# A change to a kernel

A Trainium2 kernel in raw Bass. Each change is traced through the code before it is run; then its result is given, and at the end why.

## The inputs

From the reference program:

~~~python
kernel_name = 'mk_dlrm_tower_d1_rec_r8_f508f8'
~~~

The reference program's inputs, by name, type and shape:

~~~text
r_dense_features: float32 [512, 128]
ids: int32 [512, 26]
tbl_0: float32 [12500, 128]
tbl_1: float32 [1000, 128]
tbl_2: float32 [12500, 128]
tbl_3: float32 [125000, 128]
tbl_4: float32 [12500, 128]
tbl_5: float32 [12500, 128]
tbl_6: float32 [12500, 128]
tbl_7: float32 [1000, 128]
tbl_8: float32 [12500, 128]
tbl_9: float32 [1250, 128]
tbl_10: float32 [1000, 128]
tbl_11: float32 [12500, 128]
tbl_12: float32 [12500, 128]
tbl_13: float32 [1000, 128]
tbl_14: float32 [1000, 128]
tbl_15: float32 [1000, 128]
tbl_16: float32 [1250, 128]
tbl_17: float32 [1000, 128]
tbl_18: float32 [1250, 128]
tbl_19: float32 [12500, 128]
tbl_20: float32 [1000, 128]
tbl_21: float32 [1000, 128]
tbl_22: float32 [1250, 128]
tbl_23: float32 [1000, 128]
tbl_24: float32 [1000, 128]
tbl_25: float32 [1000, 128]
W_top1: float32 [607, 512]
b_top1: float32 [512]
W_top2: float32 [512, 256]
b_top2: float32 [256]
W_top3: float32 [256, 1]
~~~

## The kernel

This version passes the check below.

~~~python
import concourse.bass as bass
from concourse import mybir
from contextlib import ExitStack
P = 128
BATCH = 512
TILES = BATCH // P
DIM = 128
TABLES = 26
FEATURES = TABLES + 1
H1, H2 = 512, 256
ROWS = [12500, 1000, 12500, 125000, 12500, 12500, 12500, 1000, 12500, 1250, 1000, 12500, 12500,
        1000, 1000, 1000, 1250, 1000, 1250, 12500, 1000, 1000, 1250, 1000, 1000, 1000]
ONEHOT = [15, 20, 21, 22, 23, 24, 25]
OH_PARTS = 125
OH_PARTS_MAIN = 112
KEPT_RUNS = [(16, 1, 0), (21, 6, 1)]
MAX_CHUNKS = 10
PIECE = MAX_CHUNKS // 2
RAW_SLOTS = 3
PIECE_SLOTS = 2
OH_SLOTS = 3
GROUPS = [[17, 18, 19, 20], [12, 13, 14, 15], [8, 9, 10, 11], [4, 5, 6, 7], [0, 1, 2, 3]]
GPT = len(GROUPS)
GATHER_SLOTS = 3
SPG = 4
QUAD = 32
MOVING = FEATURES + 1
HALF_GROUPS = P // SPG // 2
GSTRIDE = 128
KT = (FEATURES + 3) // 4
ET_SLOTS = TILES - 1
NK = [min(KT, FEATURES - KT * q) for q in range(4)]
BIAS_ROW = 3 * QUAD + FEATURES
DENSE2 = DIM + FEATURES * TABLES // 2
def chunks(i):
    return ROWS[ONEHOT[i]] // OH_PARTS
def pair_row(g):
    return DIM + g * TABLES - g * (g - 1) // 2
def build(nc, dense, ids, tables, w1, b1, w2, b2, w3, out):
    fp32, f32r, i32 = mybir.dt.float32, mybir.dt.float32r, mybir.dt.int32
    ALU, ACT = mybir.AluOpType, mybir.ActivationFunctionType
    NOH = len(ONEHOT)
    PIECES = 2 * NOH
    NGROUPS = GPT * TILES
    first_chunk = [sum(chunks(j) for j in range(i)) for i in range(NOH + 1)]
    ctx = ExitStack()
    with ctx:
        def sb(name, shape, dt=fp32):
            return ctx.enter_context(nc.sbuf_tensor(name, shape, dt))
        def ps(name, shape, dt=fp32):
            return ctx.enter_context(nc.psum_tensor(name, shape, dt))
        def sem(name):
            return ctx.enter_context(nc.semaphore(name))
        ident = sb("ident", [P, P])
        ids_i = sb("ids_i", [P, TILES, TABLES], i32)
        ids_f = sb("ids_f", [P, TILES, TABLES])
        ids_bc = sb("ids_bc", [P, 2, BATCH], mybir.dt.float16)
        rowid = {c: sb(f"rowid{c}", [P, c]) for c in sorted({chunks(i) for i in range(NOH)})}
        dense_sb = sb("dense_sb", [P, TILES, DIM])
        gathered = sb("gathered", [P, GATHER_SLOTS, 4, DIM])
        et_hi = sb("et_hi", [P, ET_SLOTS, P * QUAD], f32r)
        et_lo = sb("et_lo", [P, ET_SLOTS, P * MOVING], f32r)
        keep_hi = sb("keep_hi", [P, NOH, P], f32r)
        keep_lo = sb("keep_lo", [P, NOH, P], f32r)
        tab_raw = sb("tab_raw", [P, RAW_SLOTS, PIECE * DIM])
        tab_hi = sb("tab_hi", [P, PIECE_SLOTS, PIECE * DIM], f32r)
        tab_lo = sb("tab_lo", [P, PIECE_SLOTS, PIECE * DIM], f32r)
        onehot = sb("onehot", [P, OH_SLOTS, BATCH], f32r)
        dense_hi = sb("dense_hi", [P, 2, P], f32r)
        dense_lo = sb("dense_lo", [P, 2, P], f32r)
        w_raw = sb("w_raw", [P, KT, H1])
        w1_hi = sb("w1_hi", [P, KT + 1, H1], f32r)
        w1_lo = sb("w1_lo", [P, KT + 1, H1], f32r)
        w2_hi = sb("w2_hi", [P, H1 // P, H2], f32r)
        w2_lo = sb("w2_lo", [P, H1 // P, H2], f32r)
        w3_bc = sb("w3_bc", [P, H2])
        b2_row = sb("b2_row", [1, H2])
        ones_row = sb("ones_row", [1, P])
        g_raw = sb("g_raw", [P, KT, P])
        g_hi = sb("g_hi", [P, KT, P], f32r)
        g_lo = sb("g_lo", [P, KT, P], f32r)
        h1_sb = sb("h1_sb", [P, H1])
        h1t_hi = sb("h1t_hi", [P, H1 // P, P], f32r)
        h1t_lo = sb("h1t_lo", [P, H1 // P, P], f32r)
        y = sb("y", [P, TILES])
        gram_ps = ps("gram_ps", [P, 4 * 512])
        trans_ps = ps("trans_ps", [P, 2, 512])
        mlp_ps = ps("mlp_ps", [P, H1])
        misc_ps = ps("misc_ps", [P, 512])
        ids_in = sem("ids_in")
        dense_in = sem("dense_in")
        tab_in = [sem(f"tab_in{s}") for s in range(RAW_SLOTS)]
        pairs_in = sem("pairs_in")
        w1_dense_in = sem("w1_dense_in")
        w2_in = sem("w2_in")
        small_in = sem("small_in")
        gather_in = [sem(f"gather_in{s}") for s in range(GATHER_SLOTS)]
        ident_zero = sem("ident_zero")
        pool_consts = sem("pool_consts")
        dve_consts = sem("dve_consts")
        ids_f_ready = sem("ids_f_ready")
        ids_ps_ready = sem("ids_ps_ready")
        ids_bc_ready = sem("ids_bc_ready")
        tab_hi_ready = sem("tab_hi_ready")
        tab_lo_ready = sem("tab_lo_ready")
        onehot_ready = sem("onehot_ready")
        chunk_done = sem("chunk_done")
        oh_done = sem("oh_done")
        oh_copied = sem("oh_copied")
        kept_hi_back = sem("kept_hi_back")
        kept_lo_back = sem("kept_lo_back")
        w_sum_ready = sem("w_sum_ready")
        w_hi_ready = sem("w_hi_ready")
        w_lo_ready = sem("w_lo_ready")
        trans_ready = sem("trans_ready")
        trans_hi_done = sem("trans_hi_done")
        trans_lo_done = sem("trans_lo_done")
        gram_ready = sem("gram_ready")
        moved_act = sem("moved_act")
        moved_dve = sem("moved_dve")
        g_hi_ready = sem("g_hi_ready")
        g_lo_ready = sem("g_lo_ready")
        h1_ready = sem("h1_ready")
        h1_relu = sem("h1_relu")
        h1t_ready = sem("h1t_ready")
        h1t_hi_ready = sem("h1t_hi_ready")
        h1t_lo_ready = sem("h1t_lo_ready")
        h2_ready = sem("h2_ready")
        y_ready = sem("y_ready")
        y_out = sem("y_out")
        def f32(ap):
            return ap.bitcast(fp32)
        def et_cols(et, t, f0, n):
            return et[:, t % ET_SLOTS, :].rearrange("p (n f) -> p f n", n=P)[:, f0:f0 + n, :]
        def et_feature(et, f):
            return et[:, :, :].rearrange("p t (n f) -> p t n f", n=P)[:, :, :, f]
        def et_stationary(t, j):
            return et_hi[:, t % ET_SLOTS, j * P:(j + 1) * P]
        def gram_block(s, q, nk):
            v = gram_ps[QUAD * s:QUAD * s + FEATURES, :].rearrange("p (j c) -> p c j", c=GSTRIDE)
            c0 = s * MOVING + KT * q
            return v[:, c0:c0 + nk, :]
        def g_block(s, q, nk, h):
            v = g_raw[QUAD * q:QUAD * q + FEATURES, 0:nk, :].rearrange("p k (j s) -> p k s j", s=SPG)
            return v[:, :, s, h * HALF_GROUPS:(h + 1) * HALF_GROUPS]
        pair_loads = [(w_raw[BIAS_ROW:BIAS_ROW + 1, KT - 1, :], b1.rearrange("(a n) -> a n", a=1))]
        for g in range(FEATURES - 1):
            n, r = FEATURES - 1 - g, pair_row(g)
            q, k = divmod(g, KT)
            pair_loads.append((w_raw[QUAD * q + g + 1:QUAD * q + FEATURES, k, :], w1[r:r + n, :]))
            q, k = divmod(g + 1, KT)
            n = NK[q] - k
            pair_loads.append((w_raw[QUAD * q + g:QUAD * q + g + 1, k:k + n, :],
                               w1[r:r + n, :].rearrange("(a k) n -> a k n", a=1)))
            if q < 3:
                r, m = r + n, 3 - q
                pair_loads.append((w_raw[QUAD * (q + 1) + g::QUAD, :, :],
                                   w1[r:r + m * KT, :].rearrange("(a k) n -> a k n", k=KT)))
        STAGE_DENSE, STAGE_W2 = KT, KT + 1
        NSTAGES = KT + 2
        w2_raw = w_raw[:, 2:4, :].rearrange("p a n -> p (a n)").rearrange("p (c n) -> p c n", n=H2)
        block = ctx.enter_context(nc.Block())
        @block.sync
        def _(sp):
            sp.dma_start(ids_i[:, :, :], ids.rearrange("(p t) s -> p t s", t=TILES)).then_inc(ids_in, 16)
            def load_piece(n):
                i, h = n // 2, n % 2
                c = chunks(i) // 2
                if n >= RAW_SLOTS:
                    sp.wait_ge(tab_lo_ready, n - RAW_SLOTS + 1)
                src = tables[ONEHOT[i]].rearrange("(p c) d -> p (c d)", p=OH_PARTS)
                src = src[:, h * c * DIM:(h + 1) * c * DIM]
                for a, b in ((0, OH_PARTS_MAIN), (OH_PARTS_MAIN, OH_PARTS)):
                    sp.dma_start(tab_raw[a:b, n % RAW_SLOTS, 0:c * DIM], src[a:b, :])\
                      .then_inc(tab_in[n % RAW_SLOTS], 16)
            for n in range(RAW_SLOTS):
                load_piece(n)
            sp.dma_start(dense_sb[:, :, :], dense.rearrange("(p t) d -> p t d", t=TILES)).then_inc(dense_in, 16)
            sp.dma_start(w3_bc[:, :], w3.rearrange("a b -> (a b)").partition_broadcast(P)).then_inc(small_in, 16)
            sp.dma_start(b2_row[:, :], b2.rearrange("(a n) -> a n", a=1)).then_inc(small_in, 16)
            sp.wait_ge(dve_consts, 1)
            per_piece = -(-len(pair_loads) // (PIECES - RAW_SLOTS - 1))
            for n in range(RAW_SLOTS, PIECES + 1):
                for dst, src in pair_loads[(n - RAW_SLOTS) * per_piece:(n - RAW_SLOTS + 1) * per_piece]:
                    sp.dma_start(dst, src).then_inc(pairs_in, 16)
                if n < PIECES:
                    load_piece(n)
            sp.wait_ge(w_lo_ready, 2)
            sp.dma_start(w_raw[:, 0, :], w1[0:DIM, :]).then_inc(w1_dense_in, 16)
            sp.dma_start(w_raw[:, 1, :], w1[DENSE2:DENSE2 + DIM, :]).then_inc(w1_dense_in, 16)
            sp.wait_ge(w_lo_ready, 4)
            sp.dma_start(w2_raw, w2.rearrange("(c p) n -> p c n", p=P)).then_inc(w2_in, 16)
            sp.wait_ge(y_ready, TILES)
            sp.dma_start(out.rearrange("(p t) a -> p (t a)", t=TILES), y[:, :]).then_inc(y_out, 16)
            sp.wait_ge(y_out, 16)
        @block.gpsimd
        def _(pool):
            pool.memset(ident[:, :], 0.0).then_inc(ident_zero, 1)
            pool.memset(g_raw[:, KT - 1, :], 0.0).then_inc(ident_zero, 1)
            for c, r in rowid.items():
                pool.iota(r[:, :], pattern=[[1, c]], base=0, channel_multiplier=c,
                          allow_small_or_imprecise_dtypes=True).then_inc(pool_consts, 1)
            pool.wait_ge(ident_zero, 2)
            pool.affine_select(out=ident[:, :], in_=ident[:, :], compare_op=ALU.not_equal, fill=1.0, base=0,
                               pattern=[[-1, P]], channel_multiplier=1).then_inc(pool_consts, 1)
            pool.affine_select(out=g_raw[:, KT - 1, :], in_=g_raw[:, KT - 1, :], compare_op=ALU.not_equal,
                               fill=0.5, base=-BIAS_ROW, pattern=[[0, P]], channel_multiplier=1)\
                .then_inc(pool_consts, 1)
            pool.wait_ge(ids_in, 16)
            for n in range(NGROUPS):
                t, fs = n // GPT, GROUPS[n % GPT]
                if n >= GATHER_SLOTS:
                    pool.wait_ge(trans_ready, n - GATHER_SLOTS + 1)
                for f in fs:
                    if f > 0:
                        pool.indirect_dma_start(
                            out=gathered[:, n % GATHER_SLOTS, f - fs[0], :], out_offset=None, in_=tables[f - 1],
                            in_offset=bass.IndirectOffsetOnAxis(ap=ids_i[:, t, f - 1:f], axis=0),
                        ).then_inc(gather_in[n % GATHER_SLOTS], 16)
        CONSTS = len(rowid) + 2
        gather_need, gather_count = [], [0] * GATHER_SLOTS
        for n in range(NGROUPS):
            gather_count[n % GATHER_SLOTS] += 16 * sum(f > 0 for f in GROUPS[n % GPT])
            gather_need.append(gather_count[n % GATHER_SLOTS])
        order = []
        for i in range(NOH):
            order += [("ids", i + 1)] if i + 1 < NOH else []
            order += [("piece", 2 * i), ("piece", 2 * i + 1), ("group", i)]
        order += [("gram", 0, 0), ("weights", 0), ("weights", 1), ("group", 7), ("gram", 0, 1), ("weights", 2),
                  ("weights", 3), ("weights", 4), ("weights", 5), ("weights", 6), ("kept",), ("group", 8),
                  ("weights", STAGE_DENSE), ("weights", STAGE_W2), ("mlp1", 0), ("group", 9),
                  ("gram", 1, 0), ("mlp2", 0), ("group", 10), ("gram", 1, 1), ("group", 11), ("mlp1", 1),
                  ("mlp2", 1), ("group", 12), ("group", 13), ("group", 14),
                  ("gram", 2, 0), ("gram", 2, 1), ("group", 15), ("mlp1", 2), ("group", 16), ("mlp2", 2),
                  ("group", 17), ("group", 18), ("group", 19), ("gram", 3, 0), ("gram", 3, 1),
                  ("mlp1", 3), ("mlp2", 3)]
        @block.tensor
        def _(pe):
            def broadcast_ids(i):
                if i == 0:
                    pe.wait_ge(ids_f_ready, 1)
                    pe.wait_ge(pool_consts, CONSTS)
                else:
                    pe.wait_ge(ids_bc_ready, i)
                for t in range(TILES):
                    s = ONEHOT[i]
                    last = nc.tensor.transpose(misc_ps[:, t * P:(t + 1) * P],
                                               ids_f[:, t, s:s + 1].broadcast_to([P, P]), ident[:, :])
                last.then_inc(ids_ps_ready, 1)
            def piece(n):
                i, h = n // 2, n % 2
                C = chunks(i)
                bank = (i % 2) * 1024
                if h == 0 and i >= 2:
                    pe.wait_ge(oh_copied, i - 1)
                pe.wait_ge(tab_lo_ready, n + 1)
                for c in range(h * C // 2, (h + 1) * C // 2):
                    x = first_chunk[i] + c
                    pe.wait_ge(onehot_ready, x + 1)
                    cc = c - h * C // 2
                    for part, src in enumerate((tab_hi, tab_lo)):
                        last = nc.tensor.matmul(gram_ps[:, bank + part * 512:bank + (part + 1) * 512],
                                                src[0:OH_PARTS, n % PIECE_SLOTS, cc * DIM:(cc + 1) * DIM],
                                                onehot[0:OH_PARTS, x % OH_SLOTS, :],
                                                start=(c == 0), stop=(c == C - 1))
                    last.then_inc(chunk_done, 1)
            def group(n):
                t, fs = n // GPT, GROUPS[n % GPT]
                if n == 0:
                    pe.wait_ge(dense_in, 16)
                if n >= 2:
                    pe.wait_ge(trans_lo_done, n - 1)
                pe.wait_ge(gather_in[n % GATHER_SLOTS], gather_need[n])
                for a, f in enumerate(fs):
                    src = gathered[:, n % GATHER_SLOTS, a, :] if f > 0 else dense_sb[:, t, :]
                    last = nc.tensor.transpose(trans_ps[:, n % 2, a * P:(a + 1) * P], src, ident[:, :])
                last.then_inc(trans_ready, 1)
            def gram(t, h):
                if (t, h) == (0, 0):
                    pe.wait_ge(oh_copied, NOH)
                    pe.wait_ge(dve_consts, 2)
                else:
                    pe.wait_ge(moved_act, 2 * t + h)
                    pe.wait_ge(moved_dve, 2 * t + h)
                if h == 0:
                    pe.wait_ge(trans_lo_done, GPT * (t + 1))
                if t == TILES - 1 and h == 0:
                    pe.wait_ge(kept_hi_back, 1)
                    pe.wait_ge(kept_lo_back, 1)
                for jj in range(HALF_GROUPS):
                    j = h * HALF_GROUPS + jj
                    dst = gram_ps[:, jj * GSTRIDE:jj * GSTRIDE + SPG * MOVING]
                    his = et_stationary(t, j).rearrange("p (s f) -> p s f", f=QUAD)[:, :, 0:MOVING]
                    los = et_lo[:, t % ET_SLOTS, j * SPG * MOVING:(j + 1) * SPG * MOVING]
                    nc.tensor.matmul(dst.rearrange("p (s f) -> p s f", f=MOVING), et_stationary(t, j), his,
                                     start=True, stop=False)
                    last = nc.tensor.matmul(dst, et_stationary(t, j), los, start=False, stop=True)
                last.then_inc(gram_ready, 1)
            def mlp1(t):
                if t == 0:
                    pe.wait_ge(w_lo_ready, NSTAGES)
                else:
                    pe.wait_ge(y_ready, t)
                parts = [(dense_hi[:, t % 2, :], dense_lo[:, t % 2, :], KT)]
                parts += [(g_hi[:, k, :], g_lo[:, k, :], k) for k in range(KT)]
                for n, (hi, lo, k) in enumerate(parts):
                    if n == 1:
                        pe.wait_ge(g_lo_ready, t + 1)
                    nc.tensor.matmul(mlp_ps[:, :], hi, w1_hi[:, k, :], start=(n == 0), stop=False)
                    nc.tensor.matmul(mlp_ps[:, :], hi, w1_lo[:, k, :], start=False, stop=False)
                    last = nc.tensor.matmul(mlp_ps[:, :], lo, w1_hi[:, k, :], start=False, stop=(n == KT))
                last.then_inc(h1_ready, 1)
            def mlp2(t):
                if t == 0:
                    pe.wait_ge(ids_bc_ready, NOH)
                    pe.wait_ge(small_in, 32)
                else:
                    pe.wait_ge(h1t_lo_ready, t)
                pe.wait_ge(h1_relu, t + 1)
                for c in range(H1 // P):
                    last = nc.tensor.transpose(misc_ps[:, c * P:(c + 1) * P], h1_sb[:, c * P:(c + 1) * P], ident[:, :])
                last.then_inc(h1t_ready, 1)
                h2_ps = mlp_ps[:, 0:H2]
                nc.tensor.matmul(h2_ps, ones_row[:, :], b2_row[:, :], start=True, stop=False)
                pe.wait_ge(h1t_lo_ready, t + 1)
                for c in range(H1 // P):
                    nc.tensor.matmul(h2_ps, h1t_hi[:, c, :], w2_hi[:, c, :], start=False, stop=False)
                    nc.tensor.matmul(h2_ps, h1t_hi[:, c, :], w2_lo[:, c, :], start=False, stop=False)
                    last = nc.tensor.matmul(h2_ps, h1t_lo[:, c, :], w2_hi[:, c, :], start=False,
                                            stop=(c == H1 // P - 1))
                last.then_inc(h2_ready, 1)
            steps = {"ids": broadcast_ids, "piece": piece, "group": group, "gram": gram, "mlp1": mlp1, "mlp2": mlp2}
            broadcast_ids(0)
            for kind, *at in order:
                if kind in steps:
                    steps[kind](*at)
        @block.scalar
        def _(act):
            def broadcast_ids(i):
                act.wait_ge(ids_ps_ready, i + 1)
                if i >= 2:
                    act.wait_ge(onehot_ready, first_chunk[i - 1])
                nc.scalar.activation(ids_bc[:, i % 2, :], misc_ps[:, :], ACT.Copy).then_inc(ids_bc_ready, 1)
            def split_piece(n):
                c = chunks(n // 2) // 2
                act.wait_ge(tab_in[n % RAW_SLOTS], 32 * (n // RAW_SLOTS + 1))
                if n >= PIECE_SLOTS:
                    m = n - PIECE_SLOTS
                    act.wait_ge(chunk_done, first_chunk[m // 2] + (m % 2 + 1) * chunks(m // 2) // 2)
                nc.scalar.activation(tab_hi[0:OH_PARTS, n % PIECE_SLOTS, 0:c * DIM],
                                     tab_raw[0:OH_PARTS, n % RAW_SLOTS, 0:c * DIM], ACT.Copy)\
                  .then_inc(tab_hi_ready, 1)
            def copy_onehot(i):
                f = ONEHOT[i] + 1
                act.wait_ge(chunk_done, first_chunk[i + 1])
                for n, (et, keep, scale) in enumerate(((et_hi, keep_hi, 0.5), (et_lo, keep_lo, 1.0))):
                    bank = gram_ps[:, (i % 2) * 1024 + n * 512:(i % 2) * 1024 + (n + 1) * 512]
                    nc.scalar.activation(et_feature(et, f),
                                         bank[:, 0:ET_SLOTS * P].rearrange("p (t n) -> p t n", n=P), ACT.Copy,
                                         scale=scale)
                    last = nc.scalar.activation(keep[:, i, :], bank[:, ET_SLOTS * P:], ACT.Copy, scale=scale)
                last.then_inc(oh_copied, 1)
            def piece(n):
                if n + 1 < PIECES:
                    split_piece(n + 1)
                if n % 2 == 1:
                    copy_onehot(n // 2)
            def group(n):
                t, fs = n // GPT, GROUPS[n % GPT]
                act.wait_ge(trans_ready, n + 1)
                if fs[0] == 0:
                    if t >= 2:
                        act.wait_ge(h1_ready, t - 1)
                    nc.scalar.activation(dense_hi[:, t % 2, :], trans_ps[:, n % 2, 0:P], ACT.Copy)
                nc.scalar.activation(et_cols(et_hi, t, fs[0], len(fs)),
                                     trans_ps[:, n % 2, 0:len(fs) * P].rearrange("p (f n) -> p f n", n=P), ACT.Copy,
                                     scale=0.5).then_inc(trans_hi_done, 1)
            def weights(w):
                if w < KT:
                    act.wait_ge(pairs_in, 16 * len(pair_loads))
                    src, dst, scale = w_raw[:, w, :], w1_hi[:, w, :], 2.0
                elif w == STAGE_DENSE:
                    act.wait_ge(w_sum_ready, 1)
                    src, dst, scale = w_raw[:, 0, :], w1_hi[:, KT, :], 1.0
                else:
                    act.wait_ge(w2_in, 16)
                    src, dst, scale = w2_raw, w2_hi[:, :, :], 1.0
                nc.scalar.activation(dst, src, ACT.Copy, scale=scale).then_inc(w_hi_ready, 1)
            def gram(t, h):
                act.wait_ge(gram_ready, 2 * t + h + 1)
                if t == 0 and h == 0:
                    act.wait_ge(dve_consts, 3)
                elif h == 0:
                    act.wait_ge(g_lo_ready, t)
                for s in (0, 1):
                    for q in range(4):
                        last = nc.scalar.activation(g_block(s, q, NK[q], h), gram_block(s, q, NK[q]), ACT.Copy)
                last.then_inc(moved_act, 1)
                if h == 1:
                    act.wait_ge(pool_consts, CONSTS)
                    act.wait_ge(moved_act, 2 * t + 2)
                    act.wait_ge(moved_dve, 2 * t + 2)
                    if t > 0:
                        act.wait_ge(h1_ready, t)
                    nc.scalar.activation(g_hi[:, :, :], g_raw[:, :, :], ACT.Copy).then_inc(g_hi_ready, 1)
            def mlp1(t):
                act.wait_ge(h1_ready, t + 1)
                if t > 0:
                    act.wait_ge(h1t_ready, t)
                nc.scalar.activation(h1_sb[:, :], mlp_ps[:, :], ACT.Relu).then_inc(h1_relu, 1)
            def mlp2(t):
                act.wait_ge(h1t_ready, t + 1)
                if t > 0:
                    act.wait_ge(h2_ready, t)
                nc.scalar.activation(h1t_hi[:, :, :], misc_ps[:, :].rearrange("p (c n) -> p c n", n=P), ACT.Copy)\
                  .then_inc(h1t_hi_ready, 1)
            def kept():
                act.wait_ge(gram_ready, 2)
                for f0, n, i0 in KEPT_RUNS:
                    last = nc.scalar.activation(et_cols(et_hi, TILES - 1, f0, n), f32(keep_hi[:, i0:i0 + n, :]),
                                                ACT.Copy)
                last.then_inc(kept_hi_back, 1)
            steps = {"ids": broadcast_ids, "piece": piece, "group": group, "weights": weights, "gram": gram,
                     "mlp1": mlp1, "mlp2": mlp2, "kept": kept}
            broadcast_ids(0)
            split_piece(0)
            for kind, *at in order:
                steps[kind](*at)
        @block.vector
        def _(dve):
            def split_piece(n):
                c = chunks(n // 2) // 2
                dve.wait_ge(tab_hi_ready, n + 1)
                nc.vector.tensor_tensor(tab_lo[0:OH_PARTS, n % PIECE_SLOTS, 0:c * DIM],
                                        tab_raw[0:OH_PARTS, n % RAW_SLOTS, 0:c * DIM],
                                        f32(tab_hi[0:OH_PARTS, n % PIECE_SLOTS, 0:c * DIM]), ALU.subtract)\
                  .then_inc(tab_lo_ready, 1)
            def onehots(i, h):
                if h == 0:
                    dve.wait_ge(ids_bc_ready, i + 1)
                C = chunks(i)
                for c in range(h * C // 2, (h + 1) * C // 2):
                    x = first_chunk[i] + c
                    if x >= OH_SLOTS:
                        dve.wait_ge(chunk_done, x - OH_SLOTS + 1)
                    nc.vector.tensor_scalar(onehot[0:OH_PARTS, x % OH_SLOTS, :], ids_bc[0:OH_PARTS, i % 2, :],
                                            rowid[C][0:OH_PARTS, c:c + 1], None, ALU.is_equal)\
                      .then_inc(onehot_ready, 1)
            def piece(n):
                if n + 1 < PIECES:
                    split_piece(n + 1)
                    onehots((n + 1) // 2, (n + 1) % 2)
            def group(n):
                t, fs = n // GPT, GROUPS[n % GPT]
                dve.wait_ge(trans_hi_done, n + 1)
                if fs[0] == 0:
                    if t >= 2:
                        dve.wait_ge(h1_ready, t - 1)
                    nc.vector.tensor_tensor(dense_lo[:, t % 2, :], trans_ps[:, n % 2, 0:P],
                                            f32(dense_hi[:, t % 2, :]), ALU.subtract)
                nc.vector.scalar_tensor_tensor(
                    out=et_cols(et_lo, t, fs[0], len(fs)), in0=f32(et_cols(et_hi, t, fs[0], len(fs))), scalar=-2.0,
                    in1=trans_ps[:, n % 2, 0:len(fs) * P].rearrange("p (f n) -> p f n", n=P),
                    op0=ALU.mult, op1=ALU.add).then_inc(trans_lo_done, 1)
            def weights(w):
                if w == STAGE_DENSE:
                    dve.wait_ge(w1_dense_in, 32)
                    nc.vector.tensor_tensor(w_raw[:, 0, :], w_raw[:, 0, :], w_raw[:, 1, :], ALU.add)\
                      .then_inc(w_sum_ready, 1)
                dve.wait_ge(w_hi_ready, w + 1)
                if w < KT:
                    src, hi, lo, scale = w_raw[:, w, :], w1_hi[:, w, :], w1_lo[:, w, :], 2.0
                elif w == STAGE_DENSE:
                    src, hi, lo, scale = w_raw[:, 0, :], w1_hi[:, KT, :], w1_lo[:, KT, :], 1.0
                else:
                    src, hi, lo, scale = w2_raw, w2_hi[:, :, :], w2_lo[:, :, :], 1.0
                nc.vector.scalar_tensor_tensor(out=lo, in0=src, scalar=scale, in1=f32(hi), op0=ALU.mult,
                                               op1=ALU.subtract).then_inc(w_lo_ready, 1)
            def gram(t, h):
                dve.wait_ge(gram_ready, 2 * t + h + 1)
                if t > 0 and h == 0:
                    dve.wait_ge(g_hi_ready, t)
                for s in (2, 3):
                    for q in range(4):
                        last = nc.vector.tensor_copy(g_block(s, q, NK[q], h), gram_block(s, q, NK[q]))
                last.then_inc(moved_dve, 1)
                if h == 1:
                    dve.wait_ge(moved_dve, 2 * t + 2)
                    dve.wait_ge(g_hi_ready, t + 1)
                    nc.vector.tensor_tensor(g_lo[:, :, :], g_raw[:, :, :], f32(g_hi[:, :, :]), ALU.subtract)\
                      .then_inc(g_lo_ready, 1)
            def mlp2(t):
                dve.wait_ge(h1t_hi_ready, t + 1)
                nc.vector.tensor_tensor(h1t_lo[:, :, :], misc_ps[:, :].rearrange("p (c n) -> p c n", n=P),
                                        f32(h1t_hi[:, :, :]), ALU.subtract).then_inc(h1t_lo_ready, 1)
                dve.wait_ge(h2_ready, t + 1)
                if t == 0:
                    dve.wait_ge(small_in, 32)
                nc.vector.scalar_tensor_tensor(out=mlp_ps[:, H2:2 * H2], in0=mlp_ps[:, 0:H2], scalar=0.0, in1=w3_bc[:, :],
                                               op0=ALU.max, op1=ALU.mult, accum_out=y[:, t:t + 1])\
                  .then_inc(y_ready, 1)
            nc.vector.memset(w_raw[:, :, :], 0.0).then_inc(dve_consts, 1)
            dve.wait_ge(ids_in, 16)
            nc.vector.tensor_copy(ids_f[:, :, :], ids_i[:, :, :]).then_inc(ids_f_ready, 1)
            for et, f in ((et_hi, QUAD), (et_lo, MOVING)):
                nc.vector.memset(f32(et[:, :, :]).rearrange("p t (n f) -> p (t n) f", f=f)[:, :, FEATURES:], 0.0)
            nc.vector.memset(ones_row[:, :], 1.0).then_inc(dve_consts, 1)
            nc.vector.memset(g_raw[:, 0:KT - 1, :], 0.0).then_inc(dve_consts, 1)
            def kept():
                dve.wait_ge(gram_ready, 2)
                dve.wait_ge(oh_copied, NOH)
                for f0, n, i0 in KEPT_RUNS:
                    last = nc.vector.tensor_copy(et_cols(et_lo, TILES - 1, f0, n), f32(keep_lo[:, i0:i0 + n, :]))
                last.then_inc(kept_lo_back, 1)
            steps = {"piece": piece, "group": group, "weights": weights, "gram": gram, "mlp2": mlp2, "kept": kept}
            dve.wait_ge(pool_consts, CONSTS)
            split_piece(0)
            onehots(0, 0)
            for kind, *at in order:
                if kind in steps:
                    steps[kind](*at)
def kernel(**inputs):
    import numpy as _np
    import concourse.bacc as _bacc
    from concourse import mybir as _mybir
    from concourse.bass_utils import run_bass_kernel_spmd as _run
    nc = _bacc.Bacc("TRN2", target_bir_lowering=False, num_devices=1)
    arrays, aps = {}, {}
    for name, value in inputs.items():
        a = _np.ascontiguousarray(value)
        arrays[f"in_{name}"] = a
        aps[name] = nc.dram_tensor(f"in_{name}", a.shape, _mybir.dt.from_np(a.dtype), kind="ExternalInput").ap()
    out = nc.dram_tensor("out_y", (BATCH, 1), _mybir.dt.float32, kind="ExternalOutput").ap()
    build(nc, aps["r_dense_features"], aps["ids"], [aps[f"tbl_{s}"] for s in range(TABLES)],
          aps["W_top1"], aps["b_top1"], aps["W_top2"], aps["b_top2"], aps["W_top3"], out)
    return _run(nc, [arrays], core_ids=[0]).results[0]["out_y"]
~~~

## The check

Each version is built for the chip and then run in the instruction-level simulator with its race detector on. The run must end, and the outputs must be finite and agree with the reference within bounds. A version can fail by a data race, a semaphore race, a deadlock, NaN or inf, wrong values, a read of memory that it has not written, or a refusal by the build. The simulator fills memory that was never written with NaN and refuses most reads of bytes that still belong to an earlier tile. The race detector takes semaphore waits and drains, with what follows from them, as order. Queue order serves between TensorE's matmuls and transposes, except in the row-tile case below; on another engine it does not order a compute instruction's write after an earlier compute instruction's read, whatever the distance. It also counts as data races, when nothing orders them, two engines on one PSUM bank and 32-partition quadrant, reads included; two matmuls from different row tiles of one tiling mode into one bank and quadrant; and two Pool instructions in which different Q7 cores both read or both write the same 16 partitions, the cores being counted from each operand's start partition. A wait on an engine's compute instruction covers its earlier compute instructions. Most reads of SBUF or PSUM bytes last written under another tensor's name are refused, padding included.

## Change 1, to the kernel above

~~~diff
--- before.py
+++ after.py
@@ -12,12 +12,12 @@
         1000, 1000, 1000, 1250, 1000, 1250, 12500, 1000, 1000, 1250, 1000, 1000, 1000]
 ONEHOT = [15, 20, 21, 22, 23, 24, 25]
 OH_PARTS = 125
-OH_PARTS_MAIN = 112
 KEPT_RUNS = [(16, 1, 0), (21, 6, 1)]
 MAX_CHUNKS = 10
 PIECE = MAX_CHUNKS // 2
 RAW_SLOTS = 3
 PIECE_SLOTS = 2
+PAIR_LOADS_PER_PIECE = 4
 OH_SLOTS = 3
 GROUPS = [[17, 18, 19, 20], [12, 13, 14, 15], [8, 9, 10, 11], [4, 5, 6, 7], [0, 1, 2, 3]]
 GPT = len(GROUPS)
@@ -69,6 +69,7 @@
         dense_hi = sb("dense_hi", [P, 2, P], f32r)
         dense_lo = sb("dense_lo", [P, 2, P], f32r)
         w_raw = sb("w_raw", [P, KT, H1])
+        w_mask = sb("w_mask", [P, KT])
         w1_hi = sb("w1_hi", [P, KT + 1, H1], f32r)
         w1_lo = sb("w1_lo", [P, KT + 1, H1], f32r)
         w2_hi = sb("w2_hi", [P, H1 // P, H2], f32r)
@@ -90,7 +91,8 @@
         ids_in = sem("ids_in")
         dense_in = sem("dense_in")
         tab_in = [sem(f"tab_in{s}") for s in range(RAW_SLOTS)]
-        pairs_in = sem("pairs_in")
+        above_in = sem("above_in")
+        below_in = sem("below_in")
         w1_dense_in = sem("w1_dense_in")
         w2_in = sem("w2_in")
         small_in = sem("small_in")
@@ -143,19 +145,17 @@
         def g_block(s, q, nk, h):
             v = g_raw[QUAD * q:QUAD * q + FEATURES, 0:nk, :].rearrange("p k (j s) -> p k s j", s=SPG)
             return v[:, :, s, h * HALF_GROUPS:(h + 1) * HALF_GROUPS]
-        pair_loads = [(w_raw[BIAS_ROW:BIAS_ROW + 1, KT - 1, :], b1.rearrange("(a n) -> a n", a=1))]
+        above_loads, below_loads = [], []
+        for f in range(FEATURES - 1):
+            q, k = divmod(f + 1, KT)
+            r = pair_row(f) - k
+            above_loads.append((w_raw[QUAD * q + f::QUAD, :, :],
+                                w1[r:r + (4 - q) * KT, :].rearrange("(a k) n -> a k n", k=KT)))
         for g in range(FEATURES - 1):
-            n, r = FEATURES - 1 - g, pair_row(g)
             q, k = divmod(g, KT)
-            pair_loads.append((w_raw[QUAD * q + g + 1:QUAD * q + FEATURES, k, :], w1[r:r + n, :]))
-            q, k = divmod(g + 1, KT)
-            n = NK[q] - k
-            pair_loads.append((w_raw[QUAD * q + g:QUAD * q + g + 1, k:k + n, :],
-                               w1[r:r + n, :].rearrange("(a k) n -> a k n", a=1)))
-            if q < 3:
-                r, m = r + n, 3 - q
-                pair_loads.append((w_raw[QUAD * (q + 1) + g::QUAD, :, :],
-                                   w1[r:r + m * KT, :].rearrange("(a k) n -> a k n", k=KT)))
+            below_loads.append((w_raw[QUAD * q + g + 1:QUAD * q + FEATURES, k, :],
+                                w1[pair_row(g):pair_row(g) + FEATURES - 1 - g, :]))
+        below_loads.append((w_raw[BIAS_ROW:BIAS_ROW + 1, KT - 1, :], b1.rearrange("(a n) -> a n", a=1)))
         STAGE_DENSE, STAGE_W2 = KT, KT + 1
         NSTAGES = KT + 2
         w2_raw = w_raw[:, 2:4, :].rearrange("p a n -> p (a n)").rearrange("p (c n) -> p c n", n=H2)
@@ -170,21 +170,26 @@
                     sp.wait_ge(tab_lo_ready, n - RAW_SLOTS + 1)
                 src = tables[ONEHOT[i]].rearrange("(p c) d -> p (c d)", p=OH_PARTS)
                 src = src[:, h * c * DIM:(h + 1) * c * DIM]
-                for a, b in ((0, OH_PARTS_MAIN), (OH_PARTS_MAIN, OH_PARTS)):
-                    sp.dma_start(tab_raw[a:b, n % RAW_SLOTS, 0:c * DIM], src[a:b, :])\
-                      .then_inc(tab_in[n % RAW_SLOTS], 16)
+                sp.dma_start(tab_raw[0:OH_PARTS, n % RAW_SLOTS, 0:c * DIM], src).then_inc(tab_in[n % RAW_SLOTS], 16)
             for n in range(RAW_SLOTS):
                 load_piece(n)
             sp.dma_start(dense_sb[:, :, :], dense.rearrange("(p t) d -> p t d", t=TILES)).then_inc(dense_in, 16)
             sp.dma_start(w3_bc[:, :], w3.rearrange("a b -> (a b)").partition_broadcast(P)).then_inc(small_in, 16)
             sp.dma_start(b2_row[:, :], b2.rearrange("(a n) -> a n", a=1)).then_inc(small_in, 16)
             sp.wait_ge(dve_consts, 1)
-            per_piece = -(-len(pair_loads) // (PIECES - RAW_SLOTS - 1))
-            for n in range(RAW_SLOTS, PIECES + 1):
-                for dst, src in pair_loads[(n - RAW_SLOTS) * per_piece:(n - RAW_SLOTS + 1) * per_piece]:
-                    sp.dma_start(dst, src).then_inc(pairs_in, 16)
-                if n < PIECES:
-                    load_piece(n)
+            for n in range(RAW_SLOTS, PIECES):
+                a = (n - RAW_SLOTS) * PAIR_LOADS_PER_PIECE
+                for dst, src in above_loads[a:a + PAIR_LOADS_PER_PIECE]:
+                    sp.dma_start(dst, src).then_inc(above_in, 16)
+                b = a - len(above_loads)
+                if 0 <= b < PAIR_LOADS_PER_PIECE:
+                    sp.wait_ge(above_in, 16 * len(above_loads))
+                if b >= 0:
+                    for dst, src in below_loads[b:b + PAIR_LOADS_PER_PIECE]:
+                        sp.dma_start(dst, src).then_inc(below_in, 16)
+                load_piece(n)
+            for dst, src in below_loads[(PIECES - RAW_SLOTS) * PAIR_LOADS_PER_PIECE - len(above_loads):]:
+                sp.dma_start(dst, src).then_inc(below_in, 16)
             sp.wait_ge(w_lo_ready, 2)
             sp.dma_start(w_raw[:, 0, :], w1[0:DIM, :]).then_inc(w1_dense_in, 16)
             sp.dma_start(w_raw[:, 1, :], w1[DENSE2:DENSE2 + DIM, :]).then_inc(w1_dense_in, 16)
@@ -200,12 +205,17 @@
             for c, r in rowid.items():
                 pool.iota(r[:, :], pattern=[[1, c]], base=0, channel_multiplier=c,
                           allow_small_or_imprecise_dtypes=True).then_inc(pool_consts, 1)
-            pool.wait_ge(ident_zero, 2)
+            pool.memset(w_mask[:, :], 2.0).then_inc(ident_zero, 1)
+            pool.wait_ge(ident_zero, 3)
             pool.affine_select(out=ident[:, :], in_=ident[:, :], compare_op=ALU.not_equal, fill=1.0, base=0,
                                pattern=[[-1, P]], channel_multiplier=1).then_inc(pool_consts, 1)
             pool.affine_select(out=g_raw[:, KT - 1, :], in_=g_raw[:, KT - 1, :], compare_op=ALU.not_equal,
                                fill=0.5, base=-BIAS_ROW, pattern=[[0, P]], channel_multiplier=1)\
                 .then_inc(pool_consts, 1)
+            for q in range(4):
+                m = w_mask[:, 0:NK[q]]
+                pool.affine_select(out=m, in_=m, compare_op=ALU.not_equal, fill=0.0, base=-(QUAD + KT) * q,
+                                   pattern=[[-1, NK[q]]], channel_multiplier=1).then_inc(pool_consts, 1)
             pool.wait_ge(ids_in, 16)
             for n in range(NGROUPS):
                 t, fs = n // GPT, GROUPS[n % GPT]
@@ -217,7 +227,7 @@
                             out=gathered[:, n % GATHER_SLOTS, f - fs[0], :], out_offset=None, in_=tables[f - 1],
                             in_offset=bass.IndirectOffsetOnAxis(ap=ids_i[:, t, f - 1:f], axis=0),
                         ).then_inc(gather_in[n % GATHER_SLOTS], 16)
-        CONSTS = len(rowid) + 2
+        CONSTS = len(rowid) + 2 + 4
         gather_need, gather_count = [], [0] * GATHER_SLOTS
         for n in range(NGROUPS):
             gather_count[n % GATHER_SLOTS] += 16 * sum(f > 0 for f in GROUPS[n % GPT])
@@ -343,7 +353,7 @@
                 nc.scalar.activation(ids_bc[:, i % 2, :], misc_ps[:, :], ACT.Copy).then_inc(ids_bc_ready, 1)
             def split_piece(n):
                 c = chunks(n // 2) // 2
-                act.wait_ge(tab_in[n % RAW_SLOTS], 32 * (n // RAW_SLOTS + 1))
+                act.wait_ge(tab_in[n % RAW_SLOTS], 16 * (n // RAW_SLOTS + 1))
                 if n >= PIECE_SLOTS:
                     m = n - PIECE_SLOTS
                     act.wait_ge(chunk_done, first_chunk[m // 2] + (m % 2 + 1) * chunks(m // 2) // 2)
@@ -377,8 +387,9 @@
                                      scale=0.5).then_inc(trans_hi_done, 1)
             def weights(w):
                 if w < KT:
-                    act.wait_ge(pairs_in, 16 * len(pair_loads))
-                    src, dst, scale = w_raw[:, w, :], w1_hi[:, w, :], 2.0
+                    act.wait_ge(pool_consts, CONSTS)
+                    act.wait_ge(below_in, 16 * len(below_loads))
+                    src, dst, scale = w_raw[:, w, :], w1_hi[:, w, :], w_mask[:, w:w + 1]
                 elif w == STAGE_DENSE:
                     act.wait_ge(w_sum_ready, 1)
                     src, dst, scale = w_raw[:, 0, :], w1_hi[:, KT, :], 1.0
@@ -469,7 +480,7 @@
                       .then_inc(w_sum_ready, 1)
                 dve.wait_ge(w_hi_ready, w + 1)
                 if w < KT:
-                    src, hi, lo, scale = w_raw[:, w, :], w1_hi[:, w, :], w1_lo[:, w, :], 2.0
+                    src, hi, lo, scale = w_raw[:, w, :], w1_hi[:, w, :], w1_lo[:, w, :], w_mask[:, w:w + 1]
                 elif w == STAGE_DENSE:
                     src, hi, lo, scale = w_raw[:, 0, :], w1_hi[:, KT, :], w1_lo[:, KT, :], 1.0
                 else:
~~~

### Trace

**Step 1. The diff in order.**
- Constants: `OH_PARTS_MAIN` goes, `PAIR_LOADS_PER_PIECE = 4` arrives.
- SBUF: `w_mask`, [P, 7] fp32, 28 bytes per partition.
- Semaphores: `pairs_in` becomes `above_in` and `below_in`.
- `pair_loads` becomes `above_loads` and `below_loads`, all into `w_raw`.
- `load_piece`: one DMA of 125 partitions instead of two, +16 on `tab_in` per piece.
- Sync loop: new distribution of the pair loads over the pieces, one new wait on `above_in`, a tail loop.
- Pool: a memset of `w_mask`, `ident_zero` target 3, and four in-place `affine_select`s on `w_mask`. `CONSTS` grows by 4.
- Scalar: `tab_in` target 16 per use. `weights(w)` waits on `pool_consts` and `below_in`, with `w_mask[:, w:w + 1]` as scale.
- Vector: `weights(w)` takes the same mask column as scalar.

**Step 2. Table pieces.** Each `load_piece(n)` now adds 16 to slot n % 3, and `split_piece` waits for `16 * (n // RAW_SLOTS + 1)`. For n = 0 the target is 16, for n = 7 (slot 1, third use) 48, for n = 13 (slot 1, fifth use) 80. Could increments of two pieces mix? Reloading waits for `tab_lo_ready >= n - 2`, which follows the Scalar wait on the former load. The counts agree. The DMA names partitions 0 to 124, and all readers use `0:OH_PARTS`. By the rule of the Trainium skill's DMA page 125 partitions spread over fewer engines, which is only speed.

**Step 3. Addresses of the above loads.** For f = 0: divmod(1, 7) = (0, 1), r = 128 - 1 = 127, rows 127 to 154, partitions 0, 32, 64, 96. For f = 13: (2, 0), r = pair_row(13) = 128 + 338 - 78 = 388, 14 rows, partitions 77 and 109. For f = 25: (3, 5), r = 478 - 5 = 473, rows 473 to 479, partition 121. Everything is inside `w1`, which reaches at least row 606. Entry (q', k') receives row pair_row(f) + 7q' + k' - f - 1, the right pair for a larger feature. Partition sets of different f are disjoint, since f < 32.

**Step 4. What is garbage after them.** For k > 0, entries 0 to k - 1 of the first block get wrong rows. These are features at or below f. The below ones are meant to be overwritten by `below_loads`, which write column k for partitions `QUAD * q + g + 1` to `QUAD * q + 26`. The diagonal one is left to the mask. For q' = 3, k' = 6 a finite wrong row lands at partition 96 + f, where `g_raw[:, KT - 1, :]` holds 0 because `NK[3]` is 6. That product is 0. The bias goes to partition 123, outside the above set, whose maximum is 121.

**Step 5. Mask values.** The select expression is p - k - 39q. Diagonal f = 7q + k sits at partition 32q + f = 39q + k, so exactly that element gets 0. For q = 3, `NK[3]` = 6 gives partitions 117 to 122, and the bias partition 123 at column 6 stays 2.0. The values would be right.

**Step 6. Order among the mask writers.** The memset is followed by `pool.wait_ge(ident_zero, 3)`. Three increments exist on that semaphore, all from Pool memsets, so the first select is covered. Then the loop runs:
- q = 0: reads and writes `w_mask[:, 0:7]`.
- q = 1: reads and writes `w_mask[:, 0:7]`.
- q = 2: the same.
- q = 3: reads and writes `w_mask[:, 0:6]`.

Each has `out=m, in_=m` and `.then_inc(pool_consts, 1)`, yet no Pool wait stands between them. Is queue order enough, since each Q7 core handles the same partitions in each instruction? The cross-core clause does not catch it. The check, however, states that on an engine other than TensorE queue order does not order a write after an earlier read, whatever the distance. The q = 1 write covers bytes that the q = 0 instruction reads. No semaphore wait or drain joins them, and the later `pool.wait_ge(ids_in, 16)` concerns a DMA. This pair is unordered, as are the next two pairs, on every schedule.

**Step 7. The waits on the mask readers.** `CONSTS` = rowid entries + 2 + 4, and the increments are the iotas, two selects and four selects, so the total matches. Scalar waits for it before reading `w_mask`, and Vector waits for it before its steps. Both readers are ordered after the selects. That leaves the mutual order of the selects untouched.

**Step 8. The Sync distribution loop by hand.** `len(above_loads)` = 26, `len(below_loads)` = 26 + 1 = 27, n runs 3 to 13.
- n = 3: a = 0, above 0 to 3, b = -26.
- n = 8: a = 20, above 20 to 23, b = -6.
- n = 9: a = 24, above 24 and 25, b = -2, so no below loads.
- n = 10: a = 28, b = 2. `0 <= b < 4` holds, wait `above_in >= 416`, which is reachable (26 × 16). It issues `below_loads[2:6]`.
- n = 11, 12, 13: b = 6, 10, 14, issuing 6 to 17.
- Tail: index 11 × 4 - 26 = 18, issuing 18 to 26.

Are `below_loads[0]` and `[1]` issued anywhere? The n = 9 trip fails `if b >= 0`, and no other slice starts below 2. Only 25 below loads run.

**Step 9. Consequence.** `below_in` ends at 25 × 16 = 400. Scalar's `act.wait_ge(below_in, 16 * len(below_loads))` needs 432. The wait at `weights(0)` can never be met. Vector then stalls on `w_hi_ready`, Sync on `w_lo_ready >= 2`, and the output is never stored. This is a certain hang, but it comes after all the table pieces and `gram(0, 0)`.

**Step 10. Remaining places.** Above and below loads overlap in `w_raw`. The `above_in` wait, at its full total, orders the first below load after every above load. Both come after `dve_consts >= 1`, the memset of `w_raw`. The [P, 1] fp32 scale on Scalar and the [P, 1] scalar on Vector are operand forms that the ScalarE and VectorE pages of the Trainium skill describe. The Vector tensor inputs and the mask all start at partition 0, so no quadrant mismatch arises. Space growth is 28 bytes before padding.

**Step 11. Weighing.** Two faults are certain. The hang needs the run to reach `weights(0)`, after fourteen pieces. The unordered `affine_select`s on `w_mask` are among the first Pool instructions and execute long before. With the race detector on, the forecast is a data race on `w_mask` at the q = 1 select. Should the detector accept these selects, the starved wait on `below_in` would end the run as a deadlock.

Verdict before the run: it fails with a data race (chance of passing: 2 in 100).

### Result

The version failed with a data race.

~~~text
RaceCondition: Single-core race (core 0)
READ(w_mask) without proper synchronization with prior op WRITE(w_mask) which is Pool instruction #13, but this READ is only synchronized with Pool instructions through #10.
Prior Instruction I-156 :  PL TensorScalarAffineSelect out=[dt.float32@w_mask_set:[[7, 128], [1, 7]]] in=[R[Pool_zero], dt.float32@w_mask_set:[[7, 128], [1, 7]]] base=0 pattern=[[-1, 7]] channel_multiplier=1 compare_op=AluOpType.not_equal fill_value=nan  update:S[pool_consts]++1
Current Instruction I-157 :  PL TensorScalarAffineSelect out=[dt.float32@w_mask_set:[[7, 128], [1, 7]]] in=[R[Pool_zero], dt.float32@w_mask_set:[[7, 128], [1, 7]]] base=-39 pattern=[[-1, 7]] channel_multiplier=1 compare_op=AluOpType.not_equal fill_value=nan  update:S[pool_consts]++1
~~~

## Trying a fix

Step 6 found it: I-156 (#13) is the `base=0` select, I-157 the `base=-39` one, ordered only through #10, by count the `w_mask` memset. Each select needs a wait on its predecessor. Step 8's skipped `below_loads[0]` and `[1]` need mending too.

~~~diff
--- before.py
+++ after.py
@@ -183,8 +183,8 @@
                     sp.dma_start(dst, src).then_inc(above_in, 16)
                 b = a - len(above_loads)
-                if 0 <= b < PAIR_LOADS_PER_PIECE:
+                if -PAIR_LOADS_PER_PIECE < b <= 0:
                     sp.wait_ge(above_in, 16 * len(above_loads))
-                if b >= 0:
-                    for dst, src in below_loads[b:b + PAIR_LOADS_PER_PIECE]:
+                if b > -PAIR_LOADS_PER_PIECE:
+                    for dst, src in below_loads[max(b, 0):b + PAIR_LOADS_PER_PIECE]:
                         sp.dma_start(dst, src).then_inc(below_in, 16)
                 load_piece(n)
@@ -215,4 +215,5 @@
             for q in range(4):
                 m = w_mask[:, 0:NK[q]]
+                pool.wait_ge(pool_consts, len(rowid) + 2 + q)
                 pool.affine_select(out=m, in_=m, compare_op=ALU.not_equal, fill=0.0, base=-(QUAD + KT) * q,
                                    pattern=[[-1, NK[q]]], channel_multiplier=1).then_inc(pool_consts, 1)
~~~

The select for q waits for 4 + q on `pool_consts`: two iotas, two earlier selects and q mask selects, so each wait is reachable and covers its predecessor. At n = 9, b = -2: Sync waits for 416 and issues below loads 0 and 1; later trips issue 2 to 17, the tail 18 to 26, giving 432. The remaining risk is a fault behind the first, such as wrong weights in the overlapping loads, but the recounted addresses and mask agree. Chance of passing: 88 in 100.

The patched version passed the check.

The pass confirms that the two hunks together suffice; neither was tested alone, nor was the patched version run on a chip. The patch cures both faults. The cause's "Each select needs a wait on its predecessor" is too wide: for q = 0 `ident_zero` already covered the memset, so target 4 adds surplus order on two unrelated selects. Sync now issues piece 9 only after all above loads have landed; in the failing version that held only from piece 10 on.

## Why change 1 failed

The deciding rule comes from the check: semaphore waits and drains make order, and Pool queue order did not serve here. Before the change no instruction on `w_mask` existed, and each of the two in-place selects followed the `ident_zero` wait on its own memset.

For the second fault, a wait for at least a count can end only if that many increments are issued; the old single `pair_loads` list had no boundary at which a slice could skip entries.

Every mask select starts at partition 0, so each Q7 core reads only what it wrote itself. The Trainium skill's GPSIMD page reports stale bytes where a different core wrote them, so harm from this pair on a chip is unclear and was not run.

The trace in hindsight. The forecast of a data race was right. Step 6 decided it, finding no wait between the four selects. It argued from a write after an earlier read, while the message reports the read after the write in the same pair.

Steps 8 and 9 also hold on a recount. That hang was not run alone, since the race stopped the failing version first. The patched version issues all 27 below loads, so its pass does not show what the check would have reported with only the selects mended. The first result settles which fault is met first.

To carry over. When a mask is built by several in-place Pool instructions on the same columns, look for a completion wait or a drain that orders each neighbouring pair. When a list is sliced by fixed steps across a boundary with another list, run the trip that straddles the boundary and total the increments.
